# A change to a kernel

A Trainium2 kernel in raw Bass. Each change is traced through the code before it is run; then its result is given, and at the end why.

## The inputs

From the reference program:

~~~python
kernel_name = 'mk_xattn_ffn_d1_seqx_r4_61b588'
~~~

The reference program's inputs, by name, type and shape:

~~~text
x: float32 [4, 1024, 256]
ctx_1024: float32 [4, 77, 256]
fside_Bx16_0: float32 [4, 16]
L0_xattn_ln1_w: float32 [256]
L0_xattn_ln1_b: float32 [256]
L0_xattn_ln2_w: float32 [256]
L0_xattn_ln2_b: float32 [256]
L0_xattn_Wq: float32 [256, 1024]
L0_xattn_Wkv: float32 [256, 2048]
L0_xattn_Wout: float32 [1024, 256]
L0_ffn_Wr: float32 [256, 9]
L0_ffn_Wg: float32 [9, 256, 704]
L0_ffn_Wu: float32 [9, 256, 704]
L0_ffn_Wd: float32 [9, 704, 256]
~~~

## The kernel

This version passes the check below. Parts that the changes do not touch are left out, as marked.

~~~python
from contextlib import ExitStack
import concourse.bass as bass
from concourse import mybir
F32 = mybir.dt.float32
F32R = mybir.dt.float32r
F16 = mybir.dt.float16
I32 = mybir.dt.int32
U32 = mybir.dt.uint32
ALU = mybir.AluOpType
ACT = mybir.ActivationFunctionType
AX_X = mybir.AxisListType.X
P = 128
B, S, D = 4, 1024, 256
M, H, DH = 77, 16, 64
INNER = H * DH
E, FI = 9, 704
KT = D // P
T = B * S // P
TB = S // P
HK = H * M
KC = (HK + P - 1) // P
KLAST = HK - (KC - 1) * P
PAIRS = H // 2
BM = B * M
CR = (BM + P - 1) // P
EPS = 1e-5
QK_SCALE = float(DH) ** -0.5
# ... lines 28 to 34 stand in the diff
EARLY_HEADS = 4
SCORE_BANKS = [(h, min(h + HEADS_IN_BANK, H)) for h in range(0, H, HEADS_IN_BANK)]
DIRECT = len(SCORE_BANKS) - 1
PT_GROUPS = [(c, min(c + 4, KC)) for c in range(0, KC, 4)]
NG = len(PT_GROUPS)
W = 256
WB = W // P
REGION = B * S + W
NT = (2 * B * S + E * (W - 1)) // W
MAX_TILES = B * S // W
SPARE = (NT - 2 * B * S // W) * W
ROWS = E * REGION + SPARE
GATE, TOKEN = D, D + 1
ROW = D + 2
FC = (FI + P - 1) // P
FHALF = FI - (FC - 1) * P
# ... lines 51 to 54 left out
WCOLS = GUCOLS + FC * D
PIECES = [(n * FI, (n + 1) * FI) for n in range(2 * KT)] + [(GUCOLS, WCOLS - D), (WCOLS - D, WCOLS)]
assert FHALF * 2 == P and len(PIECES) == 2 * UNITS
def program(nc, x, ctx_rows, fside, ln1_w, ln1_b, ln2_w, ln2_b, wq, wkv, wout, wr, wg, wu, wd, out):
    valmat_dram = nc.dram_tensor("valmat_dram", (B, H, M, 2, D), F32).ap()
    expert_in = nc.dram_tensor("expert_in", (ROWS, ROW), F32).ap()
    with ExitStack() as ctx:
        def sem(name):
            return ctx.enter_context(nc.semaphore(name))
        def sb(name, shape, dt=F32, on=ctx):
            return on.enter_context(nc.sbuf_tensor(name, shape, dt))
        banks = ctx.enter_context(nc.psum_tensor("banks", [P, 8, 512], F32))
        bank = [banks[:, i, :] for i in range(8)]
        xs = sb("xs", [P, T * D])
        ident = sb("ident", [P, P])
        before_f = sb("before_f", [P, P])
        ones = sb("ones", [P, P])
        before = sb("before", [P, P], F16)
        ones_h = sb("ones_h", [P, P], F16)
        blank = sb("blank", [P, WB, ROW])
# ... lines 75 to 101 left out
        zn = [sb(f"zn{i}", [P, D], F32, att) for i in range(2)]
        zn_t = [[sb(f"zn_t{i}_{n}", [P, KT, P], F32R, att) for n in ("hi", "lo")] for i in range(2)]
        xn_t = [sb(f"xn_t{i}", [P, KT, P], F32, att) for i in range(2)]
        x_stats = sb("x_stats", [P, T, 6], F32, att)
# ... lines 106 to 115 left out
        row_min = [sb(f"row_min{i}", [P, H], F32, att) for i in range(2)]
        row_sum = [sb(f"row_sum{i}", [P, H], F32, att) for i in range(2)]
        row_inv = [sb(f"row_inv{i}", [P, H], F32, att) for i in range(2)]
# ... lines 119 to 125 left out
        prep = ExitStack()
        wkv_hi = sb("wkv_hi", [P, KT, 2 * INNER], F32R, prep)
        wkv_lo = sb("wkv_lo", [P, KT, 2 * INNER], F32R, prep)
        wq_sb = sb("wq_sb", [P, KT, INNER], F32, prep)
        wout_sb = sb("wout_sb", [P, PAIRS, 2, D], F32, prep)
        v_t = sb("v_t", [P, PAIRS, BM], F32, prep)
        c_sb = sb("c_sb", [M, B, D], F32, prep)
        c_t = sb("c_t", [P, KT, BM], F32, prep)
        mix = sb("mix", [P, KT, D], F32, prep)
        prep.close()
        keymat = [sb(f"keymat_{n}", [P, B, KT * HK], F32R, att) for n in ("hi", "lo")]
        prep = ExitStack()
        wq_head = sb("wq_head", [P, PAIRS, 2, D], F32, prep)
        k_head = sb("k_head", [P, PAIRS, 2, BM], F32, prep)
        early = ExitStack()
        wkv_sb = sb("wkv_sb", [P, KT, 2 * INNER], F32, early)
        c_stats = sb("c_stats", [M, B, 6], F32, early)
        c_mv = sb("c_mv", [M, B, 2], F32, early)
        c_rstd = sb("c_rstd", [M, B], F32, early)
        c_parts = [sb(f"c_{n}", [P, KT, BM], F32R, early) for n in ("hi", "lo")]
        ln_cols = sb("ln_cols", [P, 4, KT], F32, early)
        q_mix = sb("q_mix", [P, KT], F32, early)
        side = sb("side", [P, B, H], F32, early)
        side_scale = sb("side_scale", [P, B, H], F32, early)
        side_shift = sb("side_shift", [P, B, H], F32, early)
        early.close()
        val_st = [sb(f"val_st{i}", [P, STORE_HEADS, 2, D], F32R, prep) for i in range(STORE_BUFFERS)]
        prep.close()
        prob = [sb(f"prob{i}", [P, HK], F32, att) for i in range(2)]
        prob_t = [[sb(f"prob_t{i}_{n}", [P, KC, P], F32R, att) for n in ("hi", "lo")] for i in range(2)]
        valmat = sb("valmat", [P, 2, KC, 2, D], F32R, att)
        att.close()
        ffn = ExitStack()
        tok = [sb(f"tok{i}", [P, WB, ROW], F32, ffn) for i in range(2)]
        tok_t = [[sb(f"tok_t{i}_{n}", [P, KT, W], F32R, ffn) for n in ("hi", "lo")] for i in range(2)]
        wgt = [sb(f"wgt{i}", [P, WCOLS], F32, ffn) for i in range(2)]
        wgt_hi = [sb(f"wgt_hi{i}", [P, WCOLS], F32R, ffn) for i in range(2)]
        wgt_lo = [sb(f"wgt_lo{i}", [P, WCOLS], F32R, ffn) for i in range(2)]
        gate_act = [sb(f"gate_act{i}", [P, 2, W], F32, ffn) for i in range(2)]
        hid_f = [sb(f"hid_f{i}", [P, 2, W], F32, ffn) for i in range(2)]
        hid = [[sb(f"hid{i}_{n}", [P, FC, W], F32R, ffn) for n in ("hi", "lo")] for i in range(2)]
        res = [sb(f"res{i}", [P, WB, D], F32, ffn) for i in range(2)]
        tok_gate = [sb(f"tok_gate{i}", [P, WB], F32, ffn) for i in range(2)]
        tok_id = [sb(f"tok_id{i}", [P, WB], I32, ffn) for i in range(2)]
# ... lines 170 to 174 left out
        def product(to, a, b, first, last):
            nc.tensor.matmul(to, a[0], b[0], start=first, stop=False)
            nc.tensor.matmul(to, a[0], b[1], start=False, stop=False)
            return nc.tensor.matmul(to, a[1], b[0], start=False, stop=last)
        x_loaded = [sem(f"x_loaded{b}") for b in range(B)]
# ... lines 180 to 187 left out
        wq_loaded = sem("wq_loaded")
        wout_loaded = sem("wout_loaded")
        small_loaded = sem("small_loaded")
        consts_zero = sem("consts_zero")
        consts_made = sem("consts_made")
# ... lines 193 to 195 left out
        mix_made = sem("mix_made")
# ... lines 197 to 201 left out
        prep_made = sem("prep_made")
        prep_moved = sem("prep_moved")
        keys_made = sem("keys_made")
        keys_moved = sem("keys_moved")
        mat_made = sem("mat_made")
        mat_hi = sem("mat_hi")
        mat_lo = sem("mat_lo")
# ... lines 209 to 253 left out
        tails_stored = sem("tails_stored")
        wgu_loaded = [sem(f"wgu_loaded{i}") for i in range(2)]
        wd_loaded = [sem(f"wd_loaded{i}") for i in range(2)]
        tok_loaded = [sem(f"tok_loaded{i}") for i in range(2)]
        tok_turned = sem("tok_turned")
        tok_moved = sem("tok_moved")
        tok_split = sem("tok_split")
        weights_hi = sem("weights_hi")
        weights_split = sem("weights_split")
        hid_made = sem("hid_made")
        hid_hi = sem("hid_hi")
        pads_zeroed = sem("pads_zeroed")
        gu_done = sem("gu_done")
        silu_done = sem("silu_done")
# ... lines 268 to 280 stand in the diff
        TURN_AT = MATS - len(LAST_BANKS)
        VAL_LOAD = 2 * 16
# ... lines 283 to 288 stand in the diff
            return m - 7 if m < TURN_AT else max(n for n in range(TURN_AT) if n % 8 == LAST_BANKS[m - TURN_AT]) + 1
        def val_place(m):
            return m // STORE_PAIRS, m % STORE_PAIRS
        def stored_before(n):
            return sum(16 * len(BATCH_PARTS[i % CR]) for i in range(n % STORE_BUFFERS, n, STORE_BUFFERS))
        def context_rows(r):
            return min(P, BM - r * P)
        def key_place(m):
            return (m - VALS) // KT, (m - VALS) % KT
        LOOP0, UNROLL = 7, 8
        def all_steps(eng, step):
            for s in range(LOOP0):
                step(s, s)
            with eng.Fori(0, T // UNROLL - 1) as i:
# ... lines 303 to 306 left out
        def batch_of(t, c):
            return t // TB if isinstance(t, int) else (t - c) // UNROLL + c // UNROLL
# ... lines 309 to 316 left out
        def turned_chunks(c0, c1):
            return [(P, c0, c1)] if c1 < KC else [(P, c0, c1 - 1), (KLAST, c1 - 1, c1)]
        def turned_bank(t, g, rows, m0, m1):
            return banks[0:rows, 3 + (t * NG + g) % 2, m0 * P:m1 * P].rearrange("p (c n) -> p c n", n=P)
        ACT_TAILS = E // 2
        def store_tail(eng, e):
            row = eng.value_load(tail_row[0:1, e:e + 1], min_val=0, max_val=E * REGION - W)
            eng.dma_start(expert_in[bass.ds(row, W), :].rearrange("(a p) d -> p a d", p=P), blank[:]).then_inc(tails_stored, 16)
        block = ctx.enter_context(nc.Block())
        @block.sync
        def _(sp):
            sp.dma_start(c_sb[:], ctx_rows.rearrange("b k d -> k b d")).then_inc(ctx_loaded, 16)
            for i, v in enumerate((ln1_w, ln1_b, ln2_w, ln2_b)):
                sp.dma_start(ln_cols[:, i, :], v.rearrange("(k p) -> p k", p=P),
# ... lines 331 to 347 stand in the diff
                sp.dma_start(expert_in[at:at + W, :].rearrange("(a p) d -> p a d", p=P), blank[:]).then_inc(spare_stored, 16)
            sp.dma_start(out[B * S:, :].rearrange("(a p) d -> p a d", p=P), blank[:, :, 0:D]).then_inc(sums_stored, 16)
            for n in range(STORES):
                r, i = n % CR, n % STORE_BUFFERS
                heads = slice(n // CR * STORE_HEADS, (n // CR + 1) * STORE_HEADS)
                sp.wait_ge(mat_lo, (n + 1) * STORE_PAIRS)
                for r0, r1, b in BATCH_PARTS[r]:
                    k = r * P + r0 - b * M
                    sp.dma_start(valmat_dram[b, heads, k:k + r1 - r0, :, :].rearrange("h k two n -> k h (two n)"),
                                 val_st[i][r0:r1].rearrange("k h two n -> k h (two n)").bitcast(F32)).then_inc(val_stored[i], 16)
            for n in range(STORES, STORES + STORE_BUFFERS):
                sp.wait_ge(val_stored[n % STORE_BUFFERS], stored_before(n))
            sp.wait_ge(mat_made, MATS)
            def store_sums(t0, t1):
                sp.wait_ge(att_added, t1)
                sp.dma_start(out[t0 * P:t1 * P, :].rearrange("(t p) d -> p t d", p=P),
                             xs[:, t0 * D:t1 * D].rearrange("p (t d) -> p t d", d=D)).then_inc(sums_stored, 16)
            for b in range(B):
                if b:
                    sp.wait_ge(valmat_loaded, b * VAL_LOAD)
                if b == 2:
                    store_sums(0, TB)
                if b >= 2:
                    sp.wait_ge(att_done, (b - 1) * TB)
# ... lines 372 to 375 left out
            for b in range(1, B - 1):
                store_sums(b * TB, (b + 1) * TB)
            def load_gate_up(e, i, needed=None):
                gate, up = (w[bass.ds(e, 1), :, :].rearrange("a (k p) f -> p (a k) f", p=P) for w in (wg, wu))
                to = gate_up_of(wgt[i])
                sp.dma_start(to[:, :, 0:FI], gate, cond=needed).then_inc(wgu_loaded[i], 16)
                sp.dma_start(to[:, :, FI:FI + FHALF], up[:, :, FULL:FI], cond=needed).then_inc(wgu_loaded[i], 16)
                sp.dma_start(to[:, :, FI + FHALF:GU], up[:, :, 0:FULL], cond=needed).then_inc(wgu_loaded[i], 16)
            def load_down(e, i, needed=None):
                rows = wd[bass.ds(e, 1), :, :].rearrange("a f n -> (a f) n")
                to = down_of(wgt[i])
                sp.dma_start(to[:, 0:FC - 1, :], rows[0:FULL, :].rearrange("(c p) n -> p c n", p=P), cond=needed).then_inc(wd_loaded[i], 16)
                for n in range(2):
                    sp.dma_start(to[n * FHALF:(n + 1) * FHALF, FC - 1, :], rows[FULL:FI, :], cond=needed).then_inc(wd_loaded[i], 16)
# ... lines 390 to 399 left out
            store_sums(T - TB, T - 2)
# ... lines 401 to 437 left out
        def _(pool):
            nc.gpsimd.memset(blank[:], 0.0).then_inc(consts_zero, 1)
            nc.gpsimd.memset(ident[:], 0.0).then_inc(consts_zero, 1)
            nc.gpsimd.memset(ones[:], 1.0).then_inc(consts_zero, 1)
            nc.gpsimd.memset(minus_half[:], -0.5).then_inc(consts_zero, 1)
            nc.gpsimd.memset(eps[:], EPS).then_inc(consts_zero, 1)
            pool.wait_ge(consts_zero, 5)
            nc.gpsimd.affine_select(out=ident[:], in_=ident[:], compare_op=ALU.not_equal, fill=1.0, base=0,
                                    pattern=[[-1, P]], channel_multiplier=1).then_inc(consts_made, 1)
            nc.gpsimd.affine_select(out=before_f[:], in_=ones[:], compare_op=ALU.is_gt, fill=0.0, base=0,
                                    pattern=[[1, P]], channel_multiplier=-1).then_inc(consts_made, 1)
            for to, step, n in ((expert_ids, 1, E), (region_start, REGION, E), (picks_sum, REGION // P, E), (tile_ids, 1, NT),
                                (tile_steps, W, MAX_TILES)):
                nc.gpsimd.iota(to[:], pattern=[[step, n]], base=0, channel_multiplier=0,
                               allow_small_or_imprecise_dtypes=True).then_inc(consts_made, 1)
            for to, first, n in ((token_ids[:], 0, T), (blank[:, :, TOKEN], B * S, WB)):
                nc.gpsimd.iota(to, pattern=[[P, n]], base=first, channel_multiplier=1,
                               allow_small_or_imprecise_dtypes=True).then_inc(blank_made, 1)
            pool.wait_ge(consts_made, 2)
            nc.gpsimd.tensor_copy(before[:], before_f[:]).then_inc(consts_made, 1)
            nc.gpsimd.tensor_copy(ones_h[:], ones[:]).then_inc(consts_made, 1)
            pool.wait_ge(ctx_stats, 1)
            nc.gpsimd.tensor_tensor(c_rstd[:], c_rstd[:], minus_half[0:M, 0:B], ALU.pow).then_inc(ctx_rstd, 1)
            pool.wait_ge(consts_made, 9)
            pool.wait_ge(ctx_rstd, 1)
            for i in range(2):
# ... lines 464 to 466 left out
                nc.gpsimd.memset(wq_head[other, :, i, :], 1.0 / D).then_inc(halves_filled, 1)
# ... lines 468 to 473 left out
            def make_rows(t, c):
                row = xn[c % 4]
                pool.wait_ge(gate_made, t + 1)
                nc.gpsimd.tensor_tensor(row[:, 1, GATE:GATE + 1], gap_exp[c % 2][:], row[:, 0, GATE:GATE + 1], ALU.mult
                                        ).then_inc(rows_made, 1)
                nc.gpsimd.tensor_copy(row[:, 1, 0:D], row[:, 0, 0:D]).then_inc(rows_made, 1)
# ... lines 480 to 489 left out
            def gate_sum(t, c):
                pool.wait_ge(gap_exp_done, t + 1)
                nc.gpsimd.tensor_tensor(gate_den[c % 2][:], gap_exp[c % 2][:], ones[:, 0:1], ALU.add).then_inc(gate_den_made, 1)
            def divide(t, i):
                p = prob[i][:].rearrange("p (h k) -> p h k", h=H)
                pool.wait_ge(inv_done, t + 1)
                nc.gpsimd.tensor_tensor(p, p, row_inv[i][:].unsqueeze(2).to_broadcast([P, H, M]), ALU.mult
                                        ).then_inc(prob_ready, 1)
            def step(s, c):
                if has(s, 3):
                    pool.wait_ge(y_stats_made, s - 2)
                    nc.gpsimd.tensor_tensor(y_var[:], y_mv[:, 1:2], eps[:], ALU.add).then_inc(y_var_made, 1)
# ... lines 502 to 520 left out
            def add_results(j, i):
                pool.wait_ge(res_ready, j + 1)
                pool.sem_inc(results_begun, 1)
                for a in range(WB):
                    nc.gpsimd.indirect_dma_start(out, bass.IndirectOffsetOnAxis(ap=tok_id[i][:, a:a + 1], axis=0),
                                                 res[i][:, a, :], None, compute_op=ALU.add).then_inc(added, 16)
# ... lines 527 to 531 left out
            pool.wait_ge(sums_stored, 16 * (B + 2))
# ... lines 533 to 541 left out
                    note(j + 2, u)
            pool.wait_ge(tok_noted, NT)
            for j in range(NT - 2, NT):
                add_results(j, j % 2)
        @block.scalar
        def _(act):
            def empty(n, to, src):
                act.wait_ge(prep_made, n + 1)
                nc.scalar.activation(to, src, ACT.Copy).then_inc(prep_moved, 1)
            def round_kv(pieces):
                for i in pieces:
                    act.wait_ge(wkv_loaded[i], 16)
                    nc.scalar.activation(wkv_hi[:, :, KV_PIECES[i]], wkv_sb[:, :, KV_PIECES[i]], ACT.Copy).then_inc(wkv_hi_made, 1)
            round_kv(range(2))
# ... lines 556 to 574 stand in the diff
                act.wait_ge(mat_made, m + 1)
                if n >= STORE_BUFFERS and c == 0:
                    act.wait_ge(val_stored[i], stored_before(n))
                nc.scalar.activation(val_st[i][0:rows, 2 * c:2 * c + 2, 0, :],
                                     mat_bank(m)[0:rows, :].rearrange("p (h n) -> p h n", h=2), ACT.Copy).then_inc(mat_hi, 1)
            def normed_plus_one(t, i):
                nc.scalar.activation(zn[i][:], xs[:, bass.ds(t * D, D)], ACT.Identity,
                                     bias=x_off[:, bass.ds(t, 1)], scale=x_rstd[:, bass.ds(t, 1)]).then_inc(zn_ready, 1)
            def turn_move(s, c):
                act.wait_ge(turn_done, s + 2)
                src = bank[5].rearrange("p (k n) -> p k n", n=P)
                if has(s, -1):
                    ins = nc.scalar.activation(zn_t[(c + 1) % 2][0][:], src[:, 0:KT, :], ACT.Copy)
                if has(s, 3):
                    ins = nc.scalar.activation(xn_t[(c + 1) % 2][:], src[:, KT:2 * KT, :], ACT.Copy)
                ins.then_inc(turn_moved, 1)
            for m in range(VALS, MATS):
                h, k = key_place(m)
                at = k * HK + h * M
# ... lines 594 to 596 left out
                nc.scalar.activation(keymat[0][:, :, at:at + M], mat_bank(m)[:, 0:BM].rearrange("p (b k) -> p b k", b=B),
# ... lines 598 to 601 left out
            def softmax_exp(t, c, h0, h1):
                act.wait_ge(scores_moved, t * DIRECT + (-(-h1 // HEADS_IN_BANK)))
                for h in range(h0, h1):
                    p = prob[c % 2][:, h * M:(h + 1) * M]
                    ins = nc.scalar.activation(p, p, ACT.Exp, scale=-1.0, accum_out=row_sum[c % 2][:, h:h + 1])
                return ins
            def softmax_last(t, c):
                act.wait_ge(row_min_made, t + 1)
                h0, h1 = SCORE_BANKS[DIRECT]
                for h in range(h0, h1):
                    ins = nc.scalar.activation(prob[c % 2][:, h * M:(h + 1) * M], bank[DIRECT][:, (h - h0) * M:(h - h0 + 1) * M],
                                               ACT.Exp, bias=row_min[c % 2][:, h:h + 1], scale=-1.0,
                                               accum_out=row_sum[c % 2][:, h:h + 1])
                ins.then_inc(last_exp_done, 1)
            def prob_round(t, c, g):
                act.wait_ge(prob_turned, t * NG + (g + 1))
                c0, c1 = PT_GROUPS[g]
                for rows, m0, m1 in turned_chunks(c0, c1):
                    ins = nc.scalar.activation(prob_t[c % 2][0][0:rows, m0:m1, :],
                                               turned_bank(c, g, rows, m0 - c0, m1 - c0), ACT.Copy)
                ins.then_inc(prob_moved, 1)
# ... lines 623 to 641 left out
            def tok_move(j, i):
                act.wait_ge(tok_turned, j + 1)
                nc.scalar.activation(tok_t[i][0][:].rearrange("p k n -> p (k n)"), bank[4 + i], ACT.Copy).then_inc(tok_moved, 1)
# ... lines 645 to 652 left out
            def silu(j, i, u):
# ... lines 654 to 657 left out
                else:
                    nc.scalar.activation(gate_act[q][:, 0, :], bank[2 * q][:, 0:W], ACT.Silu)
                    nc.scalar.activation(gate_act[q][FHALF:P, 1, :], bank[2 * q + 1][0:FHALF, 0:W], ACT.Silu).then_inc(silu_done, 1)
# ... lines 661 to 668 left out
            def res_move(j, i):
# ... lines 670 to 673 left out
                for a in range(WB):
                    ins = nc.scalar.activation(res[i][:, a, :], bank[6 + i][:, a * D:(a + 1) * D], ACT.Copy, scale=tok_gate[i][:, a:a + 1])
                ins.then_inc(res_ready, 1)
# ... lines 677 to 698 left out
            for j in range(1, 3):
                expert_step(j, j % 2)
            with act.Fori(0, (NT - 4) // 2) as it:
                for u in range(2):
                    expert_step(it * 2 + (3 + u), 1 - u)
            expert_step(NT - 1, 1, ahead=False, behind_at=UNITS - 1)
            res_move(NT - 1, 1)
        @block.tensor
        def _(pe):
            def fill(n):
                if n >= 4:
                    pe.wait_ge(prep_moved, n - 3)
                return prep_bank(n)
            pe.wait_ge(consts_made, 2)
# ... lines 713 to 720 stand in the diff
                    mm = product(to[:, 0:BM], [w[:, k, c * P:(c + 1) * P] for w in (wkv_hi, wkv_lo)],
                                 [x[:, k, :] for x in c_parts], k == 0, k == KT - 1)
                return mm
            for c in range(PAIRS):
                pe.wait_ge(wkv_split, 2 if c < PAIRS // 2 else 4)
                if c >= 4:
# ... lines 727 to 742 stand in the diff
                n, c = val_place(m)
                r, rows = n % CR, context_rows(n % CR)
# ... lines 745 to 751 stand in the diff
            def turn(s, c):
                if c >= 0:
                    pe.wait_ge(turn_moved, s + 1)
                    pe.wait_ge(zn_split, s + 1 if has(s, 0) else T)
                if has(s, -1):
                    pe.wait_ge(zn_ready, s + 2)
                    for k in range(KT):
                        mm = nc.tensor.transpose(bank[5][:, k * P:(k + 1) * P], zn[(c + 1) % 2][:, k * P:(k + 1) * P], ident[:])
                if has(s, 3):
                    pe.wait_ge(xn_ready, s - 2)
                    for k in range(KT):
                        mm = nc.tensor.transpose(bank[5][:, (KT + k) * P:(KT + k + 1) * P],
                                                 xn[(c - 3) % 4][:, 0, k * P:(k + 1) * P], ident[:])
                mm.then_inc(turn_done, 1)
            for m in range(VALS, MATS):
# ... lines 767 to 771 left out
                nc.tensor.matmul(mat_bank(m)[:, 0:BM], wq_head[:, h // 2, h % 2, k * P:(k + 1) * P], k_head[:, h // 2, h % 2, :],
                                 start=True, stop=True).then_inc(mat_made, 1)
            def scores(s, c, i):
                h0, h1 = SCORE_BANKS[i]
                b = batch_of(s, c)
                for k in range(KT):
                    at = k * HK + h0 * M
                    mm = product(bank[i][:, 0:(h1 - h0) * M], [z[:, k, :] for z in zn_t[c % 2]],
                                 [part_of(z, b)[:, at:at + (h1 - h0) * M] for z in keymat], k == 0, k == KT - 1)
                return mm
            def turn_probs(t, c, g):
# ... lines 783 to 785 left out
                for m in range(c0, c1):
                    n = P if m < KC - 1 else KLAST
                    mm = nc.tensor.transpose(bank[3 + (c * NG + g) % 2][0:n, (m - c0) * P:(m - c0 + 1) * P],
                                             prob[c % 2][:, m * P:m * P + n], ident[:])
                mm.then_inc(prob_turned, 1)
            def attend(t, c, g):
                pe.wait_ge(prob_split, t * NG + (g + 1))
                vals = half_of(valmat, batch_of(t, c))
                for m in range(*PT_GROUPS[g]):
                    n = P if m < KC - 1 else KLAST
                    mm = product(bank[6][:, 0:D], [p[0:n, m, :] for p in prob_t[c % 2]],
                                 [vals[0:n, m, i, :] for i in range(2)], m == 0, m == KC - 1)
                return mm
            def step(s, c):
# ... lines 800 to 803 left out
                if has(s, 4):
# ... lines 805 to 807 left out
                    for k in range(KT):
                        mm = nc.tensor.matmul(bank[7][:, 0:E], xn_t[c % 2][:, k, :], wr_sb[:, k, :],
                                              start=k == 0, stop=k == KT - 1)
                    mm.then_inc(logits_done, 1)
# ... lines 812 to 829 left out
                if has(s, 4):
                    pe.wait_ge(picks_ready, s - 3)
                    nc.tensor.matmul(bank[7][:, 16:16 + E], before[:], picks[:], start=True, stop=False)
                    nc.tensor.matmul(bank[7][:, 16:16 + E], ones_h[:], picks_sum[:], start=False, stop=True
                                     ).then_inc(ranks_done, 1)
                if has(s, 2):
# ... lines 836 to 839 left out
                    for g in range(NG):
                        mm = attend(s - 2, c - 2, g)
                    mm.then_inc(att_done, 1)
            all_steps(pe, step)
            pe.wait_ge(slot_ready, T)
            nc.tensor.matmul(bank[7][:, 16:16 + E], ones_h[:], picks_sum[:], start=True, stop=True).then_inc(ranks_done, 1)
            def tok_turn(j, i):
# ... lines 847 to 849 left out
                for k in range(KT):
                    for a in range(WB):
                        mm = nc.tensor.transpose(bank[4 + i][:, k * W + a * P:k * W + (a + 1) * P],
                                                 tok[i][:, a, k * P:(k + 1) * P], ident[:])
                mm.then_inc(tok_turned, 1)
            def gate_up(j, i, u):
# ... lines 856 to 861 left out
                for f in range(2 * u, 2 * u + 2):
                    starts = [(0, f * P), (W, FI + FHALF + f * P)] if f < FC - 1 else [(0, FULL)]
                    for at, col in starts:
                        for k in range(KT):
                            mm = product(bank[2 * q + f % 2][:, at:at + W], [x[:, k, col:col + P] for x in w],
                                         [x[:, k, :] for x in tok_t[i]], k == 0, k == KT - 1)
                mm.then_inc(gu_done, 1)
            def down(j, i):
# ... lines 870 to 874 left out
                for a in range(WB):
                    to = bank[6 + i][:, a * D:(a + 1) * D]
                    h = [x[:, :, a * P:(a + 1) * P] for x in hid[i]]
                    for f in range(FC - 1):
                        product(to, [x[:, f, :] for x in h], [x[:, f, :] for x in w], f == 0, False)
                    for x in w:
                        mm = nc.tensor.matmul(to, h[0][:, FC - 1, :], x[:, FC - 1, :], start=False, stop=x is w[1])
                mm.then_inc(down_done, 1)
# ... lines 883 to 900 left out
        def _(dve):
            def settle():
                dve.drain()
            dve.wait_ge(ctx_loaded, 16)
            for b in range(B):
                nc.vector.bn_stats(c_stats[:, b, :], c_sb[:, b, :])
            settle()
            for b in range(B):
                nc.vector.bn_aggr(c_mv[:, b, :], c_stats[:, b, :])
            settle()
            nc.vector.tensor_scalar(c_rstd[:], c_mv[:, :, 1], EPS, None, ALU.add).then_inc(ctx_stats, 1)
            dve.wait_ge(ctx_rstd, 1)
            for b in range(B):
# ... lines 914 to 919 stand in the diff
                    dve.wait_ge(wkv_hi_made, i + 1)
                    nc.vector.tensor_tensor(wkv_lo[:, :, cols], wkv_sb[:, :, cols], wkv_hi[:, :, cols].bitcast(F32),
                                            ALU.subtract).then_inc(wkv_split, 1)
            rest_kv(range(2))
# ... lines 924 to 945 stand in the diff
                    own = slice(i * DH, (i + 1) * DH)
                    other = slice((1 - i) * DH, (2 - i) * DH)
                    keys = bank[4 + c % 4][own, 0:BM].rearrange("p (b k) -> p b k", b=B)
                    for rows, by in ((own, side_scale), (other, side_shift)):
                        ins = nc.vector.tensor_tensor(k_head[rows, c, i, :].rearrange("p (b k) -> p b k", b=B), keys,
                                                      by[own, :, 2 * c + i].unsqueeze(2).to_broadcast([DH, B, M]), ALU.mult)
                ins.then_inc(keys_moved, 1)
            def mat_rest(m):
                dve.wait_ge(mat_hi, m + 1)
                if m < VALS:
                    n, c = val_place(m)
                    i, rows = n % STORE_BUFFERS, context_rows(n % CR)
                    hi, lo = (val_st[i][0:rows, 2 * c:2 * c + 2, part, :] for part in range(2))
                    src = mat_bank(m)[0:rows, :].rearrange("p (h n) -> p h n", h=2)
                    if n >= STORE_BUFFERS and c == 0:
                        dve.wait_ge(val_stored[i], stored_before(n))
                else:
                    h, k = key_place(m)
                    at = k * HK + h * M
# ... lines 965 to 979 stand in the diff
            nc.vector.tensor_tensor(x_var[:], x_stats[:, :, 2], x_stats[:, :, 5], ALU.add)
            settle()
            nc.vector.tensor_scalar(x_mean[:], x_mean[:], 0.5, None, ALU.mult)
            nc.vector.scalar_tensor_tensor(out=x_odd[:], in0=x_odd[:], scalar=0.25, in1=x_odd[:], op0=ALU.mult, op1=ALU.mult)
            settle()
# ... lines 985 to 991 stand in the diff
            settle()
            nc.vector.tensor_tensor(x_var2[:], x_var2[:], x_rstd[:], ALU.mult)
            settle()
            nc.vector.tensor_scalar(x_var2[:], x_var2[:], EPS, None, ALU.add).then_inc(x_var2_made, 1)
            for m in range(VALS, X_OFF_AT):
                mat_rest(m)
            dve.wait_ge(x_rstd_pow2, 1)
            nc.vector.tensor_tensor(x_rstd[:], x_rstd[:], x_var2[:], ALU.mult)
            settle()
            nc.vector.scalar_tensor_tensor(out=x_off[:], in0=x_mean[:], scalar=-1.0, in1=x_rstd[:], op0=ALU.mult, op1=ALU.mult)
            settle()
            nc.vector.tensor_scalar(x_off[:], x_off[:], 1.0, None, ALU.add).then_inc(x_off_made, 1)
            def zn_rest(s, c):
                dve.wait_ge(turn_moved, s + 2)
                to = zn_t[(c + 1) % 2]
                nc.vector.tensor_tensor(to[1][:], bank[5][:, 0:KT * P].rearrange("p (k n) -> p k n", n=P), to[0][:].bitcast(F32),
                                        ALU.subtract).then_inc(zn_split, 1)
# ... lines 1009 to 1012 left out
            def prob_rest(t, c, g):
                c0, c1 = PT_GROUPS[g]
                dve.wait_ge(prob_moved, t * NG + (g + 1))
                for rows, m0, m1 in turned_chunks(c0, c1):
                    hi, lo = (p[0:rows, m0:m1, :] for p in prob_t[c % 2])
                    ins = nc.vector.tensor_tensor(lo, turned_bank(c, g, rows, m0 - c0, m1 - c0), hi.bitcast(F32), ALU.subtract)
                ins.then_inc(prob_split, 1)
            def add_attention(t):
                dve.wait_ge(att_done, t + 1)
                row = xs[:, bass.ds(t * D, D)]
                nc.vector.tensor_tensor(row, row, bank[6][:, 0:D], ALU.add).then_inc(att_added, 1)
                settle()
                nc.vector.bn_stats(y_stats[:], row)
                settle()
                nc.vector.bn_aggr(y_mv[:], y_stats[:]).then_inc(y_stats_made, 1)
            def normalise(t, c):
# ... lines 1029 to 1031 left out
                nc.vector.tensor_scalar(xn[c % 4][:, 0, 0:D], xs[:, bass.ds(t * D, D)], y_mv[:, 0:1], y_rstd[:],
                                        ALU.subtract, ALU.mult).then_inc(xn_ready, 1)
            def softmax_min(t, c):
                for i, (h0, h1) in enumerate(SCORE_BANKS):
                    dve.wait_ge(scores_done, t * len(SCORE_BANKS) + (i + 1))
                    ins = nc.vector.tensor_reduce(row_min[c % 2][:, h0:h1], bank[i][:, 0:(h1 - h0) * M].rearrange("p (h k) -> p h k", k=M),
                                                  AX_X, ALU.min)
                ins.then_inc(row_min_made, 1)
            def softmax_in(t, c):
                settle()
                for i, (h0, h1) in enumerate(SCORE_BANKS[:DIRECT]):
                    nc.vector.tensor_tensor(
                        prob[c % 2][:, h0 * M:h1 * M].rearrange("p (h k) -> p h k", k=M),
                        bank[i][:, 0:(h1 - h0) * M].rearrange("p (h k) -> p h k", k=M),
                        row_min[c % 2][:, h0:h1].unsqueeze(2).to_broadcast([P, h1 - h0, M]), ALU.subtract).then_inc(scores_moved, 1)
# ... lines 1047 to 1049 left out
            def route(t, c):
                dve.wait_ge(logits_done, t + 1)
                nc.vector.tensor_copy(logits[:], bank[7][:, 0:E])
                settle()
                nc.vector.max(top8[:], logits[:])
                settle()
                nc.vector.max_index(top8_id[:], top8[:], logits[:])
                nc.vector.tensor_tensor(gap[c % 2][:], top8[:, 1:2], top8[:, 0:1], ALU.subtract).then_inc(gap_ready, 1)
                settle()
                nc.vector.tensor_tensor(pick[:], expert_ids[:].unsqueeze(1).to_broadcast([P, 2, E]),
                                        top8_id[:, 0:2].unsqueeze(2).to_broadcast([P, 2, E]), ALU.is_equal)
                settle()
                nc.vector.tensor_tensor(picks[:], pick[:, 0, :], pick[:, 1, :], ALU.add).then_inc(picks_ready, 1)
            def allot(t, c):
                dve.wait_ge(ranks_done, t + 1)
                nc.vector.tensor_tensor(picked[:], pick[:], bank[7][:, 16:16 + E].unsqueeze(1).to_broadcast([P, 2, E]), ALU.mult)
                nc.vector.tensor_tensor(picks_sum[:], picks_sum[:], picks[:], ALU.add)
                settle()
                nc.vector.tensor_reduce(slot_f[:], picked[:], AX_X, ALU.add)
                settle()
# ... lines 1070 to 1094 left out
            dve.wait_ge(consts_made, 9)
# ... lines 1096 to 1099 left out
            nc.vector.tensor_copy(next_row[:], bank[7][:, 16:16 + E])
            settle()
            nc.vector.tensor_tensor(count[:], next_row[:], region_start[:], ALU.subtract)
            nc.vector.tensor_copy(tail_row[:], next_row[:]).then_inc(tail_row_made, 1)
            settle()
            nc.vector.tensor_tensor(tile_used[:], count[:].unsqueeze(2).to_broadcast([P, E, MAX_TILES]),
                                    tile_steps[:].unsqueeze(1).to_broadcast([P, E, MAX_TILES]), ALU.is_gt)
            settle()
            nc.vector.tensor_reduce(tiles_of[:], tile_used[:], AX_X, ALU.add)
            settle()
            nc.vector.tensor_tensor_scan(tiles_upto[:], ones[:, 0:E], tiles_of[:], 0.0, ALU.mult, ALU.add)
            nc.vector.tensor_scalar(jump[:], tiles_of[:], -float(W), float(REGION), ALU.mult, ALU.add)
            settle()
            nc.vector.tensor_tensor(past[:], tile_ids[:].unsqueeze(2).to_broadcast([P, NT, E]),
                                    tiles_upto[:].unsqueeze(1).to_broadcast([P, NT, E]), ALU.is_ge)
            settle()
            nc.vector.tensor_reduce(table_f[:, 0, :], past[:], AX_X, ALU.add)
            settle()
            nc.vector.tensor_tensor(past[:], past[:], jump[:].unsqueeze(1).to_broadcast([P, NT, E]), ALU.mult)
            nc.vector.tensor_scalar(tile_table[:, 0, :], table_f[:, 0, :], float(E - 1), None, ALU.min)
            settle()
            nc.vector.tensor_reduce(table_f[:, 1, :], past[:], AX_X, ALU.add)
            settle()
            nc.vector.scalar_tensor_tensor(out=tile_table[:, 1, :], in0=tile_ids[:], scalar=float(W), in1=table_f[:, 1, :],
                                           op0=ALU.mult, op1=ALU.add).then_inc(table_ready, 1)
            settle()
            nc.vector.tensor_tensor(fresh_f[:, 2:NT], tile_table[:, 0, 2:NT], tile_table[:, 0, 0:NT - 2], ALU.not_equal)
            settle()
            nc.vector.tensor_copy(fresh[:, 2:NT], fresh_f[:, 2:NT]).then_inc(fresh_ready, 1)
            for i in range(2):
                ins = nc.vector.memset(down_of(wgt_lo[i])[FHALF:P, FC - 1, :].bitcast(U32), 0)
            ins.then_inc(pads_zeroed, 1)
            def tok_rest(j, i):
                dve.wait_ge(tok_moved, j + 1)
                nc.vector.tensor_tensor(tok_t[i][1][:].rearrange("p k n -> p (k n)"), bank[4 + i],
                                        tok_t[i][0][:].rearrange("p k n -> p (k n)").bitcast(F32), ALU.subtract).then_inc(tok_split, 1)
            def rest_pieces(j, i, u):
                for n in range(2 * u, 2 * u + 2):
# ... lines 1138 to 1140 left out
                    nc.vector.tensor_tensor(wgt_lo[i][0:rows, p0:p1], wgt[i][0:rows, p0:p1], wgt_hi[i][0:rows, p0:p1].bitcast(F32),
                                            ALU.subtract).then_inc(weights_split, 1)
            def hidden(j, i, u):
                q = (i * UNITS + u) % 2
                dve.wait_ge(silu_done, j * UNITS + (u + 1))
                if u < UNITS - 1:
                    nc.vector.tensor_tensor(hid_f[q][:], gate_act[q][:], banks[:, 2 * q:2 * q + 2, W:2 * W], ALU.mult).then_inc(hid_made, 1)
                else:
                    nc.vector.tensor_tensor(hid_f[q][:, 0, :], gate_act[q][:, 0, :], bank[2 * q][:, W:2 * W], ALU.mult)
                    nc.vector.tensor_tensor(hid_f[q][0:FHALF, 1, :], gate_act[q][FHALF:P, 1, :], bank[2 * q + 1][FHALF:P, 0:W], ALU.mult
                                            ).then_inc(hid_made, 1)
            def hid_rest(j, i, u):
# ... lines 1153 to 1155 left out
                if u < UNITS - 1:
                    nc.vector.tensor_tensor(lo[:, 2 * u:2 * u + 2, :], hid_f[q][:], hi[:, 2 * u:2 * u + 2, :].bitcast(F32), ALU.subtract
                                            ).then_inc(hid_ready, 1)
                else:
                    nc.vector.tensor_tensor(lo[:, FC - 2, :], hid_f[q][:, 0, :], hi[:, FC - 2, :].bitcast(F32), ALU.subtract)
                    nc.vector.tensor_tensor(hi[FHALF:P, FC - 1, :], hid_f[q][0:FHALF, 1, :], hi[0:FHALF, FC - 1, :].bitcast(F32),
                                            ALU.subtract).then_inc(hid_ready, 1)
# ... lines 1163 to 1186 left out
def kernel(**inputs):
# ... lines 1188 to 1196 left out
    args.append(nc.dram_tensor("result", (B * S + W, D), F32, kind="ExternalOutput").ap())
    program(nc, *args)
    r = run_bass_kernel_spmd(nc, [arrays], core_ids=[0])
    return r.results[0]["result"][:B * S].reshape(B, S, D)
~~~

## The check

Each version is built for the chip and then run in the instruction-level simulator with its race detector on. The run must end, and the outputs must be finite and agree with the reference within bounds. A version can fail by a data race, a semaphore race, a deadlock, NaN or inf, wrong values, a read of memory that it has not written, or a refusal by the build. The simulator fills memory that was never written with NaN and refuses most reads of bytes that still belong to an earlier tile.

## Change 1, to the kernel above

~~~diff
--- before.py
+++ after.py
@@ -28,7 +28,7 @@
 BATCH_PARTS = [[(max(r * P, b * M) - r * P, min(r * P + P, b * M + M) - r * P, b)
                 for b in range(B) if max(r * P, b * M) < min(r * P + P, b * M + M)] for r in range(CR)]
 KV_PIECES = [slice(n * INNER + i * INNER // 2, n * INNER + (i + 1) * INNER // 2) for i in range(2) for n in range(2)]
-STATS_EARLY = 20
+STATS_EARLY = 9
 STORE_HEADS = 4
 STORE_BUFFERS = 4
 HEADS_IN_BANK = 512 // M
@@ -268,13 +268,14 @@
         hid_ready = sem("hid_ready")
         down_done = sem("down_done")
         res_ready = sem("res_ready")
-        PREP_V = 0
-        PREP_WQ = PREP_V + PAIRS
-        PREP = PREP_WQ + PAIRS
+        PREP_WQ = 0
+        PREP_V = PREP_WQ + PAIRS
+        PREP = PREP_V + PAIRS
         STORE_PAIRS = STORE_HEADS // 2
         STORES = H // STORE_HEADS * CR
         VALS = STORES * STORE_PAIRS
         MATS = VALS + H * KT
+        STATS_OVER = 3 * VALS // 4
         X_OFF_AT = (VALS + MATS) // 2
         KEYS_EARLY = VALS + SCORE_BANKS[DIRECT][0] * KT
         LAST_BANKS = (6, 7, 3)
@@ -283,6 +284,8 @@
         GU_LOADS = DOWN_LOADS = 3 * 16
         def prep_bank(n):
             return bank[n % 4]
+        def ctx_bank(k):
+            return bank[6 + k]
         def mat_bank(m):
             return bank[m % 8 if m < TURN_AT else LAST_BANKS[m - TURN_AT]]
         def mats_before(m):
@@ -331,17 +334,20 @@
                              allow_slow_non_contiguous=True).then_inc(small_loaded, 16)
             sp.dma_start(side[:], fside.partition_broadcast(P)).then_inc(small_loaded, 16)
             sp.dma_start(wr_sb[:], wr.rearrange("(k p) e -> p k e", p=P)).then_inc(small_loaded, 16)
+            sp.dma_start(wq_sb[:], wq.rearrange("(k p) n -> p k n", p=P)).then_inc(wq_loaded, 16)
             for i, cols in enumerate(KV_PIECES):
                 sp.dma_start(wkv_sb[:, :, cols], wkv.rearrange("(k p) n -> p k n", p=P)[:, :, cols]
                              ).then_inc(wkv_loaded[i], 16)
-            sp.dma_start(wq_sb[:], wq.rearrange("(k p) n -> p k n", p=P)).then_inc(wq_loaded, 16)
+            tokens = x.rearrange("b (t p) d -> p (b t) d", p=P)
+            def load_x(b):
+                sp.dma_start(xs[:, b * TB * D:(b + 1) * TB * D].rearrange("p (t d) -> p t d", d=D),
+                             tokens[:, b * TB:(b + 1) * TB, :]).then_inc(x_loaded[b], 16)
+            load_x(0)
             by_half = wout.rearrange("(c two p) n -> two p c n", two=2, p=DH)
             for i in range(2):
                 sp.dma_start(wout_sb[i * DH:(i + 1) * DH, :, i, :], by_half[i]).then_inc(wout_loaded, 16)
-            tokens = x.rearrange("b (t p) d -> p (b t) d", p=P)
-            for b in range(B):
-                sp.dma_start(xs[:, b * TB * D:(b + 1) * TB * D].rearrange("p (t d) -> p t d", d=D),
-                             tokens[:, b * TB:(b + 1) * TB, :]).then_inc(x_loaded[b], 16)
+            for b in range(1, B):
+                load_x(b)
             sp.wait_ge(blank_made, 2)
             for i in range(SPARE // W):
                 at = E * REGION + i * W
@@ -556,19 +562,19 @@
             act.wait_ge(small_loaded, 96)
             for k in range(KT):
                 act.wait_ge(ctx_made, k + 1)
-                nc.scalar.activation(c_t[:, k, :], prep_bank(k)[:, 0:BM], ACT.Identity,
+                nc.scalar.activation(c_t[:, k, :], ctx_bank(k)[:, 0:BM], ACT.Identity,
                                      bias=ln_cols[:, 1, k:k + 1], scale=ln_cols[:, 0, k:k + 1]).then_inc(ctx_turned, 1)
             act.wait_ge(ctx_turned, KT)
             nc.scalar.activation(c_parts[0][:], c_t[:], ACT.Copy).then_inc(ctx_hi, 1)
             round_kv(range(2, len(KV_PIECES)))
-            for c in range(PAIRS):
-                empty(PREP_V + c, v_t[:, c, :], prep_bank(PREP_V + c)[:, 0:BM])
             for c in range(PAIRS):
                 act.wait_ge(prep_made, PREP_WQ + c + 1)
                 for i in range(2):
                     rows = slice(i * DH, (i + 1) * DH)
                     ins = nc.scalar.activation(wq_head[rows, c, i, :], prep_bank(PREP_WQ + c)[rows, 0:D], ACT.Copy)
                 ins.then_inc(prep_moved, 1)
+            for c in range(PAIRS):
+                empty(PREP_V + c, v_t[:, c, :], prep_bank(PREP_V + c)[:, 0:BM])
             for m in range(VALS):
                 n, c = val_place(m)
                 i, rows = n % STORE_BUFFERS, context_rows(n % CR)
@@ -713,8 +719,16 @@
             pe.wait_ge(ctx_normed, 1)
             for k in range(KT):
                 for b in range(B):
-                    mm = nc.tensor.transpose(bank[k][:, b * M:(b + 1) * M], c_sb[:, b, k * P:(k + 1) * P], ident[0:M, 0:M])
+                    mm = nc.tensor.transpose(ctx_bank(k)[:, b * M:(b + 1) * M], c_sb[:, b, k * P:(k + 1) * P], ident[0:M, 0:M])
                 mm.then_inc(ctx_made, 1)
+            pe.wait_ge(mix_made, 1)
+            pe.wait_ge(wq_loaded, 16)
+            for c in range(PAIRS):
+                to = fill(PREP_WQ + c)
+                for k in range(KT):
+                    mm = nc.tensor.matmul(to[:, 0:D], wq_sb[:, k, c * P:(c + 1) * P], mix[:, k, :],
+                                          start=k == 0, stop=k == KT - 1)
+                mm.then_inc(prep_made, 1)
             pe.wait_ge(ctx_split, 1)
             def turned_kv(to, c):
                 for k in range(KT):
@@ -727,16 +741,6 @@
                     pe.wait_ge(keys_moved, c - 3)
                 turned_kv(bank[4 + c % 4], c).then_inc(keys_made, 1)
                 turned_kv(fill(PREP_V + c), PAIRS + c).then_inc(prep_made, 1)
-            pe.wait_ge(mix_made, 1)
-            pe.wait_ge(wq_loaded, 16)
-            for c in range(PAIRS):
-                to = fill(PREP_WQ + c)
-                for k in range(KT):
-                    mm = nc.tensor.matmul(to[:, 0:D], wq_sb[:, k, c * P:(c + 1) * P], mix[:, k, :],
-                                          start=k == 0, stop=k == KT - 1)
-                mm.then_inc(prep_made, 1)
-            pe.wait_ge(prep_moved, PREP_WQ)
-            pe.wait_ge(keys_moved, PAIRS)
             pe.wait_ge(halves_filled, 4)
             pe.wait_ge(wout_loaded, 32)
             for m in range(VALS):
@@ -745,7 +749,9 @@
                 c += n // CR * STORE_PAIRS
                 if m < 4:
                     pe.wait_ge(prep_moved, PREP - 3 + m)
-                if m >= 8:
+                elif m < 8:
+                    pe.wait_ge(keys_moved, PAIRS - 7 + m)
+                else:
                     pe.wait_ge(mat_lo, mats_before(m))
                 nc.tensor.matmul(mat_bank(m)[0:rows, :], v_t[:, c, r * P:r * P + rows], wout_sb[:, c, :, :].rearrange("p h n -> p (h n)"),
                                  start=True, stop=True).then_inc(mat_made, 1)
@@ -914,6 +920,22 @@
                 ins = nc.vector.tensor_scalar(c_sb[:, b, :], c_sb[:, b, :], c_mv[:, b, 0:1], c_rstd[:, b:b + 1],
                                               ALU.subtract, ALU.mult)
             ins.then_inc(ctx_normed, 1)
+            dve.wait_ge(small_loaded, 96)
+            dve.wait_ge(consts_zero, 5)
+            dve.wait_ge(consts_made, 1)
+            nc.vector.tensor_tensor(q_mix[:], ln_cols[:, 3, :], ln_cols[:, 2, :], ALU.subtract)
+            nc.vector.tensor_scalar(side_scale[:], side[:], 1.0, -QK_SCALE, ALU.add, ALU.mult)
+            nc.vector.tensor_scalar(side_shift[:], side[:], -QK_SCALE, None, ALU.mult)
+            settle()
+            nc.vector.tensor_scalar(q_mix[:], q_mix[:], 1.0 / D, None, ALU.mult)
+            settle()
+            for k in range(KT):
+                nc.vector.tensor_scalar(mix[:, k, :], blank[:, 0, 0:D], q_mix[:, k:k + 1], None, ALU.add)
+            settle()
+            for k in range(KT):
+                ins = nc.vector.tensor_scalar(mix[:, k, k * P:(k + 1) * P], ident[:], ln_cols[:, 2, k:k + 1], q_mix[:, k:k + 1],
+                                              ALU.mult, ALU.add)
+            ins.then_inc(mix_made, 1)
             def rest_kv(pieces):
                 for i in pieces:
                     cols = KV_PIECES[i]
@@ -924,22 +946,11 @@
             dve.wait_ge(ctx_hi, 1)
             nc.vector.tensor_tensor(c_parts[1][:], c_t[:], c_parts[0][:].bitcast(F32), ALU.subtract).then_inc(ctx_split, 1)
             rest_kv(range(2, len(KV_PIECES)))
-            dve.wait_ge(small_loaded, 96)
-            dve.wait_ge(consts_zero, 5)
-            dve.wait_ge(consts_made, 1)
-            nc.vector.tensor_tensor(q_mix[:], ln_cols[:, 3, :], ln_cols[:, 2, :], ALU.subtract)
-            nc.vector.tensor_scalar(side_scale[:], side[:], 1.0, -QK_SCALE, ALU.add, ALU.mult)
-            nc.vector.tensor_scalar(side_shift[:], side[:], -QK_SCALE, None, ALU.mult)
-            settle()
-            nc.vector.tensor_scalar(q_mix[:], q_mix[:], 1.0 / D, None, ALU.mult)
-            settle()
-            for k in range(KT):
-                nc.vector.tensor_scalar(mix[:, k, :], blank[:, 0, 0:D], q_mix[:, k:k + 1], None, ALU.add)
-            settle()
-            for k in range(KT):
-                ins = nc.vector.tensor_scalar(mix[:, k, k * P:(k + 1) * P], ident[:], ln_cols[:, 2, k:k + 1], q_mix[:, k:k + 1],
-                                              ALU.mult, ALU.add)
-            ins.then_inc(mix_made, 1)
+            def token_stats(t0, t1):
+                for t in range(t0, t1):
+                    dve.wait_ge(x_loaded[t // TB], 16)
+                    nc.vector.bn_stats(x_stats[:, t, :], xs[:, t * D:(t + 1) * D])
+            token_stats(0, STATS_EARLY)
             for c in range(PAIRS):
                 dve.wait_ge(keys_made, c + 1)
                 for i in range(2):
@@ -965,15 +976,10 @@
                     hi, lo = (z[:, :, at:at + M] for z in keymat)
                     src = mat_bank(m)[:, 0:BM].rearrange("p (b k) -> p b k", b=B)
                 nc.vector.tensor_tensor(lo, src, hi.bitcast(F32), ALU.subtract).then_inc(mat_lo, 1)
-            def token_stats(t0, t1):
-                for t in range(t0, t1):
-                    dve.wait_ge(x_loaded[t // TB], 16)
-                    nc.vector.bn_stats(x_stats[:, t, :], xs[:, t * D:(t + 1) * D])
-            token_stats(0, STATS_EARLY)
-            for m in range(VALS // 2):
+            for m in range(STATS_OVER):
                 mat_rest(m)
                 left = T - STATS_EARLY
-                token_stats(STATS_EARLY + m * left // (VALS // 2), STATS_EARLY + (m + 1) * left // (VALS // 2))
+                token_stats(STATS_EARLY + m * left // STATS_OVER, STATS_EARLY + (m + 1) * left // STATS_OVER)
             settle()
             nc.vector.tensor_tensor(x_mean[:], x_stats[:, :, 1], x_stats[:, :, 4], ALU.add)
             nc.vector.tensor_tensor(x_odd[:], x_stats[:, :, 4], x_stats[:, :, 1], ALU.subtract)
@@ -985,7 +991,7 @@
             nc.vector.scalar_tensor_tensor(out=x_var[:], in0=x_var[:], scalar=1.0 / D, in1=x_odd[:], op0=ALU.mult, op1=ALU.add)
             settle()
             nc.vector.tensor_scalar(x_rstd[:], x_var[:], EPS, None, ALU.add).then_inc(x_stats_made, 1)
-            for m in range(VALS // 2, VALS):
+            for m in range(STATS_OVER, VALS):
                 mat_rest(m)
             dve.wait_ge(x_rstd_pow, 1)
             nc.vector.tensor_tensor(x_var2[:], x_var[:], x_rstd[:], ALU.mult)
~~~

### Trace

1. The diff, hunk by hunk.
- `STATS_EARLY` goes from 20 to 9.
- `PREP_WQ` becomes 0, `PREP_V` 8, `PREP` 16; `STATS_OVER = 3 * VALS // 4`. With H=16, CR=3: STORES=12, VALS=24, MATS=56, STATS_OVER=18.
- `ctx_bank(k)` is new: banks 6 and 7.
- Sync queue: wq loads before wkv, x[0] before wout, x[1..3] after it.
- ACT: c_t reads `ctx_bank`; the wq_head moves precede the v_t moves.
- PE: context transposes go to banks 6, 7; the wq block moves ahead of `ctx_split`; the waits `prep_moved >= PREP_WQ` and `keys_moved >= PAIRS` go away.
- PE, m in 4..7: waits `keys_moved >= PAIRS - 7 + m`.
- DVE: the mix block moves before `rest_kv(range(2))`; `token_stats(0, 9)` moves before the keys loop; the remaining stats spread over 18 matrices.

2. Loads. None of the reordered sync DMAs has a wait in front of it, and all precede `sp.wait_ge(blank_made, 2)`. Each keeps its semaphore. `load_x(0)` then `range(1, B)` gives all four batches, so `x_loaded[b]` is met for every b.

3. Mix block, moved earlier on DVE. It reads ln_cols and side (`small_loaded` 96 = six DMAs of 16), blank and ident. Is `consts_made >= 1` enough for ident, now that `ctx_hi` no longer comes before? DVE has already passed `ctx_rstd >= 1`, and Pool raises that after its own `pool.wait_ge(consts_zero, 5)` and `pool.wait_ge(consts_made, 2)`. So ident and blank's zeros are ordered. The TOKEN iota writes column 257, while mix reads 0..255. The dependent steps q_mix, scaled q_mix, full mix and diagonal block each have a `settle()` between them.

4. Cross-engine waiting. PE waits `mix_made`, which needs only loads, constants and ctx_rstd. wq fill(0..3) is free; fill(4) waits `prep_moved >= 1`. ACT reaches its first wq move after the two c_t moves (their `ctx_made` is raised earlier on PE), ctx_hi and round_kv(2, 3), which wait only for loads. DVE's `ctx_hi` wait needs ACT alone. PE then waits `ctx_split`; nothing there depends on the later keys. The key at c=4 waits `keys_moved >= 1`: DVE gets there after rest_kv (ACT's wkv_hi_made 4, ahead of the wq moves) and after nine statistics waiting x_loaded[0] and x_loaded[1]. No cycle.

5. Prep numbering. PE makes wq as n=0..7, V as n=8..15; ACT moves in that same order, waiting prep_made 1..8, then `empty(8..15)` waits 9..16. fill(8) waits prep_moved 5, so bank 0's n=4 is moved; fill(15) waits 12, so bank 3's n=11 is moved.

6. Context banks 6, 7. Key c=2 writes bank 6 and c=3 bank 7. ACT reads the transposes before ctx_turned, then ctx_hi, then DVE's ctx_split, which PE waits for before any key. The wq products stay on banks 0..3. No overlap remains.

7. The relaxed value matmuls. m=0..3 write banks 0..3 after prep_moved 13..16; bank m last held n=12+m, moved at exactly 13+m. m=4..7 write banks 4..7, last used by keys c=4..7; the wait is 5..8, which is c+1. m=8 waits mat_lo 1, a middle m=20 waits 13, as before. v_t at m=0 is pair 0, moved at 9; at m=1 pair 1, moved at 10; both under 13 and 14. From m=3 all 16 moves are done, so wq_head is complete for m>=24, and m=7's wait of 8 completes k_head.

8. val_st shares bytes with the `early` tensors. Can ACT overwrite side_scale or side_shift while DVE still reads them for c=5..7, now that `keys_moved >= PAIRS` no longer precedes m=0? Buffers 0 and 1 (16384 bytes) cover wkv_sb exactly; PE waited wkv_split 4, so its readers are finished.
Buffer 2 starts at byte 16384. Packed sizes after wkv_sb: 96 + 32 + 16 + 4928 + 32 + 8 + 256 = 5368, so side_scale lies at 5368..5624 and side_shift at 5624..5880 of buffer 2. With 32-byte rounding they lie at 5408..5920.

9. What ACT writes in buffer 2 (n=2, m=4 and 5) is part 0 of each head: a head takes 2048 bytes, hi then lo. m=4: 0..1024 and 2048..3072. m=5: 4096..5120 and 6144..7168. The two side tensors fall wholly in head 2's lo part, 5120..6144. That part is written by DVE in `mat_rest(5)`, after the whole keys loop on the same in-order engine. So this overlap never becomes an unordered pair. It is byte-exact; the kernel already relies on interleaved disjoint slices, such as wkv_sb pieces loaded while others are read.

10. The other early tensors under buffer 2: c_stats, c_mv and c_rstd are finished before ctx_normed; c_parts is read by PE before m=0 (matmuls complete in order) and by DVE before ctx_split. ln_cols, q_mix and side are read by DVE before mix_made, and ln_cols also by ACT in the c_t moves, after which ACT waits ctx_turned.

11. keymat over the first prep set. That set adds to 75808 bytes, under keymat's 78848, so wq_head is clear of it. ACT's first keymat write waits mat_made 25; PE's reads of wq_sb, mix, v_t and wout_sb precede. DVE's writes of mix precede mix_made, which PE waited for.

12. Statistics. left = 23; m=0 covers token tile 9 + 0 to 9 + 23//18 = 10; m=9 covers 20 to 21; m=17 ends at 9 + 23 = 32. All 32 tiles are written before `settle()` and x_mean. Matrices 18..23 follow x_stats_made, so `mat_rest` runs once for each m. PE's mat_lo and the stores need only these in order. ACT's value loop, as printed, waits on mat_made and val_stored, not on statistics.

13. Weighing. No bank, wait or count fails. The riskiest access is ACT's write of val_st[2] at m=4 and 5 while keys may be unfinished; the hi-only slice `2 * c:2 * c + 2, 0, :` keeps it off the side tensors, and DVE program order covers the lo half. The remaining doubt is allocator padding beyond 64 bytes; at 64 the pair lies at 5632..6144, still inside. The forecast is a pass.

Verdict before the run: it passes the check (chance of passing: 88 in 100).

### Result

The version failed with a data race.

~~~text
RaceCondition: Single-core race (core 0)
WRITE(val_st2) without proper synchronization with prior op READ(side_scale) which is DVE instruction #60, but this WRITE is only synchronized with DVE instructions through #59.
Prior Instruction I-5491 : DVE TensorTensor wait:S[keys_made]>=7 out=[dt.float32@k_head_set+3696:[[4928, 64], [1, 308]]] in=[dt.float32@banks_set+3072:[[4096, 64], [1, 308]], dt.float32@side_scale_set+12:[[64, 64], [16, 4], [0, 77]]] op=AluOpType.mult 
Current Instruction I-5523 : DVE TensorTensor wait:S[mat_hi]>=6 out=[dt.float32r@val_st2_set+1280:[[2048, 52], [512, 2], [1, 256]]] in=[dt.float32@banks_set+2560:[[4096, 52], [1, 512]], dt.float32@val_st2_set+1024:[[2048, 52], [512, 2], [1, 256]]] op=AluOpType.subtract  update:S[mat_lo]++1
  F
~~~

## Trying a fix

The message pairs two DVE instructions. The read, #60, waits `keys_made` 7 and reads `side_scale` at element 12: c=6, i=0 of the keys loop. The write is `mat_rest(5)`: `val_st2` from element 1280, byte 5120, head 2's lo half, which covers `side_scale`. It waits only for `mat_hi` 6. Behind that stand ACT's move 5, `mat_made` 6 and PE's `keys_moved >= PAIRS - 7 + m`, which is 6 at m=5, so c=5 is the last key known finished: #59. Step 9 relied on in-order issue, which does not make an earlier read complete. Dropping `pe.wait_ge(keys_moved, PAIRS)` set it off. A repair must finish the key reads before `mat_rest`. A drain on DVE does so and keeps PE's relaxed waits; it covers `side_shift` and c=7 too.

~~~diff
--- before.py
+++ after.py
@@ -977,4 +977,5 @@
                     src = mat_bank(m)[:, 0:BM].rearrange("p (b k) -> p b k", b=B)
                 nc.vector.tensor_tensor(lo, src, hi.bitcast(F32), ALU.subtract).then_inc(mat_lo, 1)
+            settle()
             for m in range(STATS_OVER):
                 mat_rest(m)
~~~

The drain stands after the last key and the first nine statistics, so every read of `side_scale` and `side_shift` is complete before any lo half is written. It waits for no other engine, so it adds no cycle, and no count or space changes. ACT's hi halves at m=4 and 5 miss both side tensors, and the other early readers are ordered through `wkv_split`, `ctx_split`, `mix_made` and, for PE's reads of `c_parts`, `mat_made`. Left-out lines remain the main risk of a second fault. Chance of passing: 90 in 100.

The patched version passed the check.

The run confirms that a drain between the keys loop and `mat_rest` clears the race and that no second fault follows; the patched version was not run on a chip. The patch cures the fault and keeps PE's relaxed waits. "A repair must finish the key reads before `mat_rest`" is too strong: `mat_rest(5)` is the first to write over the side tensors. `mat_rest(13)` and `mat_rest(21)` write the same half of `val_st2` later, behind PE's wait for all eight keys at m=7.

## Why change 1 failed

The race detector does not take issue order on DVE as enough: a write over old operands needs a drain or a counted path behind their last read. Before the change, PE's full wait on the keys gave every value matmul that path.

On a chip. On a chip the harm is unlikely (not run): ScalarE, VectorE and GpSimdE queues are strict FIFO, and 18 printed compute instructions stand between.

The trace in hindsight. The forecast was wrong at step 9. The trace found the overlap and the exact write, then closed it with "never becomes an unordered pair", taking issue order on DVE as enough. The kernel's own `settle()` calls and the Trainium skill's VectorE page, which refuses to take queue order as safe for a dependent read, were reason to look for a drain or a semaphore path.

Step 7 had computed the relaxed waits correctly but used them only for banks, `v_t`, `wq_head` and `k_head`; the same counts had to be held against the bytes under `val_st`.

Step 13 repeats the false closure as "DVE program order covers the lo half", and its "No bank, wait or count fails" is false with it: the count of 6 at m=5 leaves c=6 and c=7 open. The byte sums recount correctly, and the patched version leaves that overlap of bytes in place and orders it.

To carry over. When a full wait such as `keys_moved >= PAIRS` is relaxed to partial counts, list every buffer that shares bytes with the later writes and trace each old read to its writer through semaphores or a drain, same-engine pairs included.
